# A change to a kernel

A Trainium2 kernel in raw Bass. Each change is traced through the code before it is run; then its result is given, and at the end why.

## The inputs

The reference program's inputs, by name, type and shape:

~~~text
x: float32 [4, 512, 512]
ctx_512: float32 [4, 512, 128]
L0_xattn_W_k: float32 [128, 128]
L0_xattn_b_k: float32 [128]
L0_xattn_ln_gamma: float32 [512]
L0_xattn_ln_beta: float32 [512]
L0_ffn_Wg: float32 [8, 512]
L0_ffn_W1: float32 [8, 352, 512]
L0_ffn_W2: float32 [8, 352, 512]
L0_ffn_W3: float32 [8, 512, 352]
~~~

## The kernel

This version passes the check below. Parts that the changes do not touch are left out, as marked.

~~~python
from contextlib import ExitStack
import numpy as np
import concourse.bass as bass
from concourse import mybir
ALU = mybir.AluOpType
ACT = mybir.ActivationFunctionType
F32, F16, BF16, I32, U32 = mybir.dt.float32, mybir.dt.float16, mybir.dt.bfloat16, mybir.dt.int32, mybir.dt.uint32
AX = mybir.AxisListType
P = 128
B, N, D = 4, 512, 512
C = 128
E, H = 8, 352
T = B * N
TPB = N // P
G = T // P
DC = D // P
HCH = [(0, 128), (128, 128), (256, 96)]
HC = len(HCH)
TOPK = 2
NT = (TOPK * T + E * (P - 1)) // P
NQ = NT + 1
ROW = D + E
XEPS, SEPS = 1e-5, 1e-6
NTHR = T // P
W12N, W3N = DC * 2 * H, HC * D
WH = W12N // 2
XAHEAD = 8
FIRST = -3
W3_ORDER = (4, 5, 6, 7, 0, 1, 2, 3)
PAIRS = E // 2
W3_LOAD_SLOT = (11, 12, 13, 14, 14, 15, 15, 16)
WARM_GATHER = 20
WARM_ROWS = 10
WARM_SLOT = 8
WARM_LATE = 8
WARM_LAST = 8
WARM_END = 10
WARM_TURN = 5
WARM_RANK = 3
WARM_START = 55
PART = (0, G - TPB, G)
GROUPS = ((0, 4), (4, 4), (8, 4), (12, 4))
NG = len(GROUPS)
TABLES = ((0, 0, 4), (1, 4, 4), (2, 8, 4), (3, 12, 2), (3, 14, 2))
COLS = TPB * TOPK
NUMBERED = 1
SPLIT = 13
ROOT = float(0x5F3759DF)
NSCALE = 2.0 ** 10
WSCALE = 2.0 ** 15
def wait(eng, sem, value):
    if isinstance(value, int) and value <= 0:
        return
    eng.wait_ge(sem, value)
def build(nc, x, xT, ctxT, wkT, bk, gamma, beta, wgT, w12, w3, out):
    ctx = ExitStack()
    with ctx:
        def sb(name, shape, dt=F32):
            return ctx.enter_context(nc.sbuf_tensor(name, shape, dt))
        def sem(name):
            return ctx.enter_context(nc.semaphore(name))
        bank = [ctx.enter_context(nc.psum_tensor(f"bank{i}", [P, 512], F32)) for i in range(8)]
        n_table = nc.dram_tensor("n_table", [T, ROW], F32, kind="Internal").ap()
        Wp = sb("Wp", [P, (E + 1) * 2 * W12N], F16)
        W3 = sb("W3", [P, E * W3N])
        wst = [Wp[:, (e + 1) * 2 * W12N:(e + 2) * 2 * W12N].bitcast(F32) for e in range(E)]
        stage = sb("stage", [P, DC * N + T])
        w3p = [stage[:, o:o + W3N].bitcast(F16) for o in (0, DC * N)]
        xT_s = stage[:, 0:DC * N]
        ctx_s = stage[:, DC * N:DC * N + T]
        wjunk = Wp[:, 0:WH].bitcast(BF16)
        x_s = [W3[:, g * D:(g + 1) * D] if g < G - TPB else stage[:, DC * N + (g - G + TPB) * D:DC * N + (g - G + TPB + 1) * D]
               for g in range(G)]
        wk_s = sb("wk_s", [P, C])
# ... lines 75 to 87 left out
        x1_s = sb("x1_s", [P, 2, D])
        n_s = sb("n_s", [P, 2, D])
        n_t = [n_s[:, 0, :], n_s[:, 1, :], x1_s[:, 0, :], x1_s[:, 1, :]]
        nT_s = sb("nT_s", [P, 2, D])
        junk = sb("junk", [P, D])
# ... lines 93 to 119 left out
        w3sh = sb("w3sh", [P, E])
        w3sc = sb("w3sc", [P, E])
        w3rec = sb("w3rec", [P, E])
        yinv = sb("yinv", [P, E])
# ... lines 124 to 173 left out
        tok16 = sb("tok16", [P, G, TOPK], F16)
        tfree = sb("tfree", [P, 2 * NQ])
        gidx = sb("gidx", [P, NQ], U32)
        sidx = sb("sidx", [P, NQ], U32)
        ecol = sb("ecol", [P, NQ])
        ecoli = sb("ecoli", [P, NQ], I32)
        half_kb = P * COLS // 2
        oh_r, oh_c = [[v.bitcast(F16).rearrange("p (r c) -> p r c", c=COLS) for v in homes] for homes in (
            (xT_s[:, 0:half_kb], xT_s[:, half_kb:2 * half_kb], kv_s[:, :], oT_s[:, :]),
            (xT_s[:, 2 * half_kb:3 * half_kb], xT_s[:, 3 * half_kb:4 * half_kb], kvg_s[:, :], kvj_s[:, :, :].rearrange("p a n -> p (a n)")))]
        cmp_t = beta_s[:, 0:NQ * E].rearrange("p (t e) -> p t e", e=E)
        zrow = prod_s
        w3junk = lwork[:, 0:W3N].bitcast(BF16)
        ng = [ng_s[:, k, :] for k in range(3)]
        nTm = [v[:, :].bitcast(F16) for v in (kvg_s, kv_s)]
        act_a = [L_s[:, k, 0:H] for k in range(2)]
        hid = [x1_s[:, k, 0:H] for k in range(2)]
        hT = [n_s[:, k, 0:HC * P].bitcast(F16).rearrange("p (k c m) -> p k (c m)", k=2, m=P) for k in range(2)]
        ym = [oT_s[:, :], kvj_s[:, :, :].rearrange("p a n -> p (a n)")]
        wm = sb("wm", [P, 2 * E])
        s_const = sem("s_const")
        s_key = sem("s_key")
        s_bk = sem("s_bk")
        s_gam = sem("s_gam")
        s_beta = sem("s_beta")
        s_cin = sem("s_cin")
        s_ctx1 = sem("s_ctx1")
        s_zst = sem("s_zst")
        s_xT = sem("s_xT")
        s_xl = [sem(f"s_xl{g}") for g in range(G)]
        s_w = [sem(f"s_wl{i}") for i in range(E)]
        s_w3 = [sem(f"s_w3_{i}") for i in range(E)]
        s_wq, s_wqp, s_wsum, s_wmax, s_wsh, s_wrs, s_wsc, s_wrec, s_winv = [
            sem(n) for n in ("s_wq", "s_wqp", "s_wsum", "s_wmax", "s_wsh", "s_wrs", "s_wsc", "s_wrec", "s_winv")]
        s_hi, s_lo = sem("s_hi"), sem("s_lo")
        s_w3q, s_w3qp, s_w3s, s_w3sh, s_w3r, s_w3sc, s_w3rec, s_yinv, s_yt = [
            sem(n) for n in ("s_w3q", "s_w3qp", "s_w3s", "s_w3sh", "s_w3r", "s_w3sc", "s_w3rec", "s_yinv", "s_yt")]
        s_w3h, s_w3l = sem("s_w3h"), sem("s_w3l")
        s_stn = [sem(f"s_stn{i}") for i in range(4)]
        s_wst = sem("s_wst")
        s_zr = sem("s_zr")
        s_ngam = sem("s_ngam")
        s_kvp, s_kv, s_kneg, s_kvc, s_kvjp, s_kvj = [sem(n) for n in ("s_kvp", "s_kv", "s_kneg", "s_kvc", "s_kvjp", "s_kvj")]
        s_Gp, s_G, s_op, s_o, s_ogp, s_prod, s_mp, s_msq, s_kvg = [
            sem(n) for n in ("s_Gp", "s_G", "s_op", "s_o", "s_ogp", "s_prod", "s_mp", "s_msq", "s_kvg")]
        s_dl, s_ed, s_wd, s_w1, s_w2, s_wi = [sem(n) for n in ("s_dl", "s_ed", "s_wd", "s_w1", "s_w2", "s_wi")]
        s_bn, s_mv, s_va, s_al, s_S, s_T, s_L, s_E, s_ei, s_x1 = [
            sem(n) for n in ("s_bn", "s_mv", "s_va", "s_al", "s_S", "s_T", "s_L", "s_E", "s_ei", "s_x1")]
        s_xn, s_sq, s_vd, s_vr, s_rs, s_n, s_nTp, s_nT, s_scp, s_top, s_ti = [
            sem(n) for n in ("s_xn", "s_sq", "s_vd", "s_vr", "s_rs", "s_n", "s_nTp", "s_nT", "s_scp", "s_top", "s_ti")]
# ... lines 224 to 228 left out
        s_ng = [sem(f"s_ng{i}") for i in range(3)]
        s_mTp, s_mT, s_ml, s_ap, s_a, s_bp, s_h, s_hTp, s_hT, s_hl, s_yp, s_y, s_wm = [
            sem(n) for n in ("s_mTp", "s_mT", "s_ml", "s_ap", "s_a", "s_bp", "s_h", "s_hTp", "s_hT", "s_hl", "s_yp", "s_y", "s_wm")]
        s_d1, s_d2, s_d3 = sem("s_d1"), sem("s_d2"), sem("s_d3")
        s_sct = sem("s_sct")
        NCONST = 21
        def hold(eng, site, *waits):
            for s, v in waits:
                wait(eng, s, v)
            if all(isinstance(v, int) for _, v in waits):
                return
            if eng is nc.vector or eng.engine == nc.vector.engine:
                eng.memset(spare_v[:, site:site + 1], 0.0)
            else:
                eng.tensor_tensor(spare_p[0:1, site:site + 1], half[0:1, :], half[0:1, :], ALU.add)
        def real(b):
            return 0 <= b < B
        def row(g):
            return 0 <= g < G
        def batch_at(s, i, ahead):
            b = (s - i) // TPB + ahead
            return b if (s - i) % TPB == 0 and real(b) else None
        def score_bank(g):
            return bank[2 + g % 3] if g >= SPLIT - 2 else bank[7]
        def turn_bank(g):
            return bank[7] if g >= SPLIT and g % 2 else bank[6]
        def ring_free(eng, q):
            eng.wait_ge(s_eoff, 3)
            eng.wait_ge(s_op, B)
            if q >= 2:
                eng.wait_ge(s_S, G)
        def ybank(t):
            return bank[7] if t % 2 else bank[4]
        block = ctx.enter_context(nc.Block())
        @block.sync
        def _(eng):
            xrows = x.rearrange("(g p) d -> g p d", p=P)
            orows = out[0:T, :].rearrange("(g p) d -> g p d", p=P)
            nrows = n_table.rearrange("(g p) d -> g p d", p=P)
            def load_x(g):
                eng.dma_start(x_s[g], xrows[g]).then_inc(s_xl[g], 16)
            def load_xT(b):
                eng.wait_ge(s_op, b)
                eng.dma_start(xT_s, xT[bass.ds(b, 1)].rearrange("a p n -> p (a n)")).then_inc(s_xT, 16)
            def load_w12(e):
                eng.dma_start(wst[e], w12[e]).then_inc(s_w[e], 16)
            for dst, src in ((ctx_s[:, 0:N], ctxT[:, 0:N]), (wk_s[:, :], wkT)):
                eng.dma_start(dst, src).then_inc(s_key, 16)
            eng.dma_start(bk_s[:, :], bk).then_inc(s_bk, 16)
            eng.dma_start(xT_s, xT[0]).then_inc(s_xT, 16)
# ... lines 279 to 291 left out
            def slot(s):
# ... lines 293 to 302 left out
                if row(s - 1):
                    g = s - 1
                    eng.wait_ge(s_x1, g + 1)
                    eng.dma_start(orows[bass.ds(g, 1)].rearrange("a p d -> (a p) d"), x_s[g]).then_inc(s_xl[g], 16)
                    eng.wait_ge(s_n, g + 1)
                    eng.dma_start(nrows[bass.ds(g, 1), :, 0:D].rearrange("a p d -> (a p) d"), n_t[g % 4]).then_inc(s_stn[g % 4], 16)
            def router_store(part):
                g0, g1 = PART[part], PART[part + 1]
                eng.wait_ge(s_d3, part + 1)
                eng.dma_start(nrows[bass.ds(g0, g1 - g0), :, D:ROW].rearrange("g p k -> p g k"),
                              wrow[:, bass.ds(g0, g1 - g0), :]).then_inc(s_wst, 16)
            for s in range(FIRST, G + 1):
                slot(s)
# ... lines 316 to 321 left out
        def _(eng):
# ... lines 323 to 336 left out
            for dst, step, n, first, mul in ((iota, 1, P, 0, 0), (thr, P, NTHR, 0, 0), (tok1, P, G, 1, 1), (dump1, 0, 1, T + 1, 1),
                                             (ecode, NTHR, E, 0, 0), (epart, 0, E, 0, 1)):
                eng.iota(dst[:, :], [[step, n]], base=first, channel_multiplier=mul,
                         allow_small_or_imprecise_dtypes=True).then_inc(s_const, 1)
            eng.memset(emask[:, :], 1.0).then_inc(s_const, 1)
            eng.memset(mone[:, :], -1.0).then_inc(s_const, 1)
# ... lines 343 to 346 left out
            eng.affine_select(out=emask[:, :], in_=emask[:, :], compare_op=ALU.is_ge, fill=0.0, base=NTHR - 1,
                              pattern=[[NTHR, E]], channel_multiplier=-1).then_inc(s_const, 1)
            def scale(g):
                k = g % 2
                eng.wait_ge(s_va, g + 1)
                wait(eng, s_T, g - 1)
                eng.tensor_tensor(alpha[:, k:k + 1], va[:, k:k + 1], half[:, :], ALU.pow).then_inc(s_al, 1)
            def norm(g):
                k = g % 2
                eng.wait_ge(s_sq, g + 1)
                eng.tensor_tensor(vd[:, k:k + 1], ssq[:, k:k + 1], inv_d[:, :], ALU.mult).then_inc(s_vd, 1)
                eng.wait_ge(s_vd, g + 1)
                eng.tensor_tensor(vr[:, k:k + 1], vd[:, k:k + 1], eps_x[:, :], ALU.add).then_inc(s_vr, 1)
                eng.wait_ge(s_vr, g + 1)
                wait(eng, s_n, g - 1)
                eng.tensor_tensor(rstd[:, k:k + 1], vr[:, k:k + 1], half[:, :], ALU.pow).then_inc(s_rs, 1)
                hold(eng, 0, (s_rs, g + 1), (s_stn[g % 4], 16 * (g // 4)), (s_nTp, g - 3))
                eng.tensor_scalar(n_t[g % 4], x_s[g], xneg[:, k:k + 1], rstd[:, k:k + 1], ALU.add, ALU.mult).then_inc(s_n, 1)
            def gamma_keys(b):
                eng.wait_ge(s_kvc, b + 1)
                wait(eng, s_ngam, 1)
                wait(eng, s_S, TPB * b)
                eng.tensor_tensor(kvg_s[:, :], kv_s[:, :], gam_s[:, :], ALU.mult).then_inc(s_kvg, 1)
            def router_gap(b):
                cols = bass.ds(b * TPB, TPB)
                eng.wait_ge(s_ti, TPB * (b + 1) + 1)
                pair = slice(b % 2 * TPB, (b % 2 + 1) * TPB)
                eng.tensor_tensor(dlt[:, cols], top[:, pair, 1], top[:, pair, 0], ALU.subtract).then_inc(s_dl, 1)
            def router_weights(part):
                g0, g1 = PART[part], PART[part + 1]
                cols = slice(g0, g1)
                eng.wait_ge(s_ed, part + 1)
                eng.tensor_tensor(wden[:, cols], edl[:, cols], ones[:, 0:g1 - g0], ALU.add).then_inc(s_wd, 1)
                eng.wait_ge(s_wd, part + 1)
                w1 = wpair[:, cols, 0:1].rearrange("p g a -> p (g a)")
                w2 = wpair[:, cols, 1:2].rearrange("p g a -> p (g a)")
                eng.tensor_tensor(w1, wden[:, cols], mone[:, 0:1].to_broadcast([P, g1 - g0]), ALU.pow).then_inc(s_w1, 1)
                eng.wait_ge(s_w1, part + 1)
                eng.tensor_tensor(w2, edl[:, cols], w1, ALU.mult).then_inc(s_w2, 1)
            def weights_by_class(part):
                g0, g1 = PART[part], PART[part + 1]
                shape = [P, g1 - g0, E]
                eng.wait_ge(s_oh, (NG - 1, NG)[part])
                eng.wait_ge(s_w1, part + 1)
                eng.tensor_tensor(wrow[:, g0:g1, :], oh[:, g0:g1, 0, :], wpair[:, g0:g1, 0:1].to_broadcast(shape), ALU.mult).then_inc(s_d1, 1)
                eng.wait_ge(s_w2, part + 1)
                eng.tensor_tensor(wsplit[:, g0:g1, :], oh[:, g0:g1, 1, :], wpair[:, g0:g1, 1:2].to_broadcast(shape), ALU.mult).then_inc(s_d2, 1)
                eng.wait_ge(s_d1, part + 1)
                eng.wait_ge(s_d2, part + 1)
                eng.tensor_tensor(wrow[:, g0:g1, :], wrow[:, g0:g1, :], wsplit[:, g0:g1, :], ALU.add).then_inc(s_d3, 1)
# ... lines 397 to 424 left out
            def gather(t):
                if t >= NT:
                    return
                wait(eng, s_mTp, t - 2)
                wait(eng, s_wm, t - 2)
                eng.indirect_dma_start(out=ng[t % 3], out_offset=None, in_=n_table,
                                       in_offset=bass.IndirectOffsetOnAxis(ap=gidx[:, t:t + 1], axis=0)).then_inc(s_ng[t % 3], 16)
            gather(0)
            gather(1)
# ... lines 434 to 437 left out
            def row_weights(t):
                eng.wait_ge(s_ng[t % 3], 16 * (t // 3 + 1))
                eng.wait_ge(s_yinv, 1)
                wait(eng, s_y, t - 1)
                eng.tensor_tensor(wm[:, t % 2 * E:(t % 2 + 1) * E], ng[t % 3][:, D:ROW], yinv[:, :], ALU.mult).then_inc(s_wm, 1)
            for t in range(NT):
# ... lines 444 to 446 left out
                wait(eng, s_sct, 16 * t)
                eng.indirect_dma_start(out=out, out_offset=bass.IndirectOffsetOnAxis(ap=sidx[:, t:t + 1], axis=0),
                                       in_=ym[t % 2], in_offset=None, compute_op=ALU.add).then_inc(s_sct, 16)
        @block.scalar
        def _(eng):
            eng.wait_ge(s_const, 5)
            eng.activation(spare_a[:, 0:1], half[:, :], ACT.Exp)
            def kv_evac(b):
                eng.wait_ge(s_kvp, b + 1)
                wait(eng, s_kvg, b)
                wait(eng, s_kneg, b)
                eng.activation(kv_s[:, :], bank[0][:, :], ACT.Identity, bias=bk_s[:, 0:1], accum_out=ksum[:, 0:1]).then_inc(s_kv, 1)
            def kvj_evac(b):
                eng.wait_ge(s_kvjp, b + 1)
                wait(eng, s_op, b)
                wait(eng, s_Gp, b)
                eng.activation(kvj_s[:, :, :].rearrange("p a n -> p (a n)"), bank[1][:, :], ACT.Copy).then_inc(s_kvj, 1)
            def o_evac(b):
                eng.wait_ge(s_op, b + 1)
                wait(eng, s_S, TPB * b)
                wait(eng, s_prod, b)
                eng.activation(oT_s[:, :], bank[1][:, :], ACT.Copy).then_inc(s_o, 1)
            def scaled(g):
                k = g % 2
                eng.wait_ge(s_S, g + 1)
                eng.wait_ge(s_al, g + 1)
                wait(eng, s_x1, g - 1)
                eng.activation(L_s[:, k, :], bank[2 + g % 3][:, :], ACT.Copy, scale=alpha[:, k:k + 1]).then_inc(s_T, 1)
            def turned(g):
                eng.wait_ge(s_nTp, g + 1)
                eng.wait_ge(s_scp, g + 1)
                eng.activation(nT_s[:, g % 2, :], turn_bank(g)[:, :], ACT.Copy).then_inc(s_nT, 1)
            def weigh(g):
                k = g % 2
                eng.wait_ge(s_L, g + 1)
                wait(eng, s_ei, g - 1)
                eng.activation(L_s[:, k, :], L_s[:, k, :], ACT.Exp, scale=-1.0, bias=lmin[:, k:k + 1],
                               accum_out=esum[:, k:k + 1]).then_inc(s_E, 1)
            def spread(g):
                k = g % 2
                eng.wait_ge(s_xn, g + 1)
                wait(eng, s_vd, g - 1)
                wait(eng, s_sq, g)
                eng.activation(junk[:, :], x_s[g], ACT.Square, bias=xneg[:, k:k + 1],
                               accum_out=ssq[:, k:k + 1]).then_inc(s_sq, 1)
# ... lines 492 to 496 left out
                    scaled(s + 1)
                if 0 <= s + 3 < 2 * E:
                    squares((s + 3) // 2, (s + 3) % 2)
                b = batch_at(s, 2, 2)
                if b is not None:
                    kv_evac(b)
                b = batch_at(s, 3, 2)
                if b is not None:
                    kvj_evac(b)
                if row(s - 1):
                    spread(s - 1)
                if row(s + 1):
                    weigh(s + 1)
                b = batch_at(s, 0, 1)
                if b is not None:
                    o_evac(b)
            def w3_square(k):
                e = W3_ORDER[2 * k]
                eng.wait_ge(s_w3[e], 16)
                eng.wait_ge(s_w3[e + 1], 16)
                wait(eng, s_w3q, k)
                eng.wait_ge(s_x1, G)
                eng.activation(w3junk[:, :], W3[:, e * W3N:(e + 2) * W3N], ACT.Square, accum_out=w3sq[:, e // 2:e // 2 + 1]).then_inc(s_w3q, 1)
            def number(q):
                eng.wait_ge(s_ohp, q + 1)
                for i in range(TPB):
                    cols = slice(i * TOPK, (i + 1) * TOPK)
                    eng.activation(oh_r[q][:, :, cols], oh_r[q][:, :, cols], ACT.Copy,
                                   scale=tok1[:, q * TPB + i:q * TPB + i + 1]).then_inc(s_ohn, 1)
            def router_exp(part):
                g0, g1 = PART[part], PART[part + 1]
                eng.wait_ge(s_dl, g1 // TPB)
                eng.activation(edl[:, g0:g1], dlt[:, g0:g1], ACT.Exp).then_inc(s_ed, 1)
            def squares(k, h):
                eng.wait_ge(s_w[k], 16)
                wait(eng, s_wq, 2 * k + h)
                eng.activation(wjunk, wst[k][:, h * WH:(h + 1) * WH], ACT.Square,
                               accum_out=wsq[:, k, h:h + 1]).then_inc(s_wq, 1)
            def w12_high(k, h):
                if k >= E:
                    return
                eng.wait_ge(s_wsc, 1)
                if k == 0:
                    eng.wait_ge(s_wq, 2 * E)
                wait(eng, s_lo, 2 * k - 1)
                eng.activation(Wp[:, 2 * k * W12N + h * WH:2 * k * W12N + (h + 1) * WH], wst[k][:, h * WH:(h + 1) * WH],
                               ACT.Copy, scale=wscale[:, k:k + 1]).then_inc(s_hi, 1)
            def weight_loads(n):
                for e in [e for e, at in zip(W3_ORDER, W3_LOAD_SLOT) if at == n]:
                    if e < TPB:
                        for g in range(e * W3N // D, (e + 1) * W3N // D):
                            eng.wait_ge(s_xl[g], 32)
                        eng.wait_ge(s_n, (e + 1) * W3N // D)
                    eng.dma_start(W3[:, e * W3N:(e + 1) * W3N], w3[e]).then_inc(s_w3[e], 16)
            eng.wait_ge(s_bk, 16)
            kv_evac(0)
            kvj_evac(0)
            o_evac(0)
            for s in range(FIRST, G + 1):
                slot(s)
            turned(G - 3)
            turned(G - 2)
            router_exp(0)
            turned(G - 1)
            number(0)
            w3_square(0)
            router_exp(1)
            w3_square(1)
            w12_high(0, 0)
            w12_high(0, 1)
            eng.activation(spare_a[:, 1:2], half[:, :], ACT.Silu)
            w3_square(2)
            w3_square(3)
            def mT_evac(t):
                if t < NT:
                    eng.wait_ge(s_mTp, t + 1)
                    wait(eng, s_bp, t - 1)
                    eng.activation(nTm[t % 2][:, 0:D], bank[5][:, :], ACT.Copy, scale=NSCALE).then_inc(s_mT, 1)
            def w3_high(t, e, c):
                if t < NT:
                    wait(eng, s_yp, t - 1)
                    eng.activation(w3p[t % 2][:, c * D:(c + 1) * D], W3[:, bass.ds(e * W3N + c * D, D)], ACT.Copy,
                                   scale=w3sc[:, bass.ds(e, 1)]).then_inc(s_w3h, 1)
            def tile(t):
                r, e = t % 2, None
                if t > 0:
                    before = eng.value_load(ecoli[0:1, t - 1:t], min_val=0, max_val=E - 1)
                if t < NT:
                    e = eng.value_load(ecoli[0:1, t:t + 1], min_val=0, max_val=E - 1)
                    eng.wait_ge(s_ap, t + 1)
                    wait(eng, s_h, t - 1)
                    eng.activation(act_a[r], bank[r][:, 0:H], ACT.Silu, scale=winv[:, bass.ds(e, 1)]).then_inc(s_a, 1)
                if t > 0:
                    eng.wait_ge(s_hTp, t)
                    wait(eng, s_yp, t - 2)
                    eng.activation(hT[1 - r][:, 0, :], bank[6][:, 0:HC * P], ACT.Copy).then_inc(s_hT, 1)
                if t == 0:
                    mT_evac(1)
                    eng.wait_ge(s_w3sc, 1)
                w3_high(t, e, 0)
                if t > 0:
                    w12_high(t + 1, 1)
                w3_high(t, e, 1)
                if t > 0:
                    mT_evac(t + 1)
                w3_high(t, e, 2)
                w12_high(t + 2, 0)
                if t > 0:
                    eng.wait_ge(s_yp, t)
                    eng.wait_ge(s_wm, t)
                    wait(eng, s_sct, 16 * (t - 2))
                    eng.activation(ym[1 - r], ybank(t - 1)[:, :], ACT.Copy, scale=wm[:, bass.ds(before + (1 - r) * E, 1)]).then_inc(s_y, 1)
            eng.wait_ge(s_et, 1)
            eng.wait_ge(s_tab, len(TABLES))
            eng.wait_ge(s_winv, 2)
            for g in range(G - TPB, G):
                eng.wait_ge(s_xl[g], 32)
            mT_evac(0)
            w12_high(1, 0)
            w12_high(1, 1)
            for t in range(NT + 1):
                tile(t)
        @block.vector
        def _(eng):
            def centre_keys(b):
                eng.wait_ge(s_kv, b + 1)
                eng.tensor_scalar(kneg[:, :], ksum[:, :], -1.0 / N, None, ALU.mult).then_inc(s_kneg, 1)
                eng.wait_ge(s_kneg, b + 1)
                eng.tensor_scalar(kv_s[:, :], kv_s[:, :], kneg[:, 0:1], None, ALU.add).then_inc(s_kvc, 1)
            def gram_copy(b):
                eng.wait_ge(s_Gp, b + 1)
                wait(eng, s_ogp, b)
                eng.tensor_scalar(G_s[:, :], bank[0][:, 0:C], 1.0 / N, None, ALU.mult).then_inc(s_G, 1)
            def square_in(b):
                eng.wait_ge(s_ogp, b + 1)
                eng.wait_ge(s_o, b + 1)
                wait(eng, s_mp, b)
                eng.tensor_tensor(prod_s[:, :], bank[0][:, :], oT_s[:, :], ALU.mult).then_inc(s_prod, 1)
            def mean_square(b):
                eng.wait_ge(s_mp, b + 1)
                eng.tensor_scalar(msq[:, :], bank[1][:, 0:TPB], N * SEPS * XEPS, None, ALU.add).then_inc(s_msq, 1)
            def x_stats(g):
                k = g % 2
                eng.wait_ge(s_xl[g], 16)
                eng.bn_stats(bn[:, k, :], x_s[g]).then_inc(s_bn, 1)
                hold(eng, 3, (s_bn, g + 1))
                eng.bn_aggr(mv[:, k, :], bn[:, k, :]).then_inc(s_mv, 1)
            def scale_in(g):
                b, i, k = g // TPB, g % TPB, g % 2
                eng.wait_ge(s_mv, g + 1)
                eng.wait_ge(s_msq, b + 1)
                wait(eng, s_al, g - 1)
                eng.tensor_scalar(va[:, k:k + 1], mv[:, k, 1:2], N * SEPS, msq[:, i:i + 1], ALU.mult, ALU.add).then_inc(s_va, 1)
            def classes(q):
                g0, m = GROUPS[q]
                i0 = g0 % TPB
                eng.wait_ge(s_ti, g0 + m + 1)
                eng.tensor_copy(ids[:, g0:g0 + m, :], topi[:, i0:i0 + m, 0:2]).then_inc(s_wi, 1)
                eng.wait_ge(s_wi, q + 1)
                eng.tensor_tensor(oh[:, g0:g0 + m, :, :], ids[:, g0:g0 + m, :, None].to_broadcast([P, m, TOPK, E]),
                                  iota[:, None, None, 0:E].to_broadcast([P, m, TOPK, E]), ALU.is_equal).then_inc(s_oh, 1)
            def class_sums(q):
                g0, m = GROUPS[q]
                eng.wait_ge(s_oh, q + 1)
                with nc.allow_low_precision(reason="whole numbers up to 8"):
                    eng.tensor_reduce(csum[:, q, :], oh[:, g0:g0 + m, :, :].rearrange("p g k e -> p e (g k)"), AX.X, ALU.add).then_inc(s_cs, 1)
# ... lines 663 to 680 left out
            def ring(j):
                q, g0, m = TABLES[j]
                i0 = g0 % TPB * TOPK
                return oh_r[q][:, :, i0:i0 + m * TOPK], oh_c[q][:, :, i0:i0 + m * TOPK], slice(g0 * TOPK, (g0 + m) * TOPK)
            def compare(j):
                by_row, by_tile, cols = ring(j)
                q, _, m = TABLES[j]
                shape = [P, P, m * TOPK]
                ring_free(eng, q)
                eng.wait_ge(s_rqf, 2 * q + 1)
                eng.tensor_tensor(by_row, steps8[:, :, 0:shape[2]], rf[:, None, cols].to_broadcast(shape), ALU.is_equal).then_inc(s_ohp, 1)
                eng.wait_ge(s_rqf, 2 * q + 2)
                eng.tensor_tensor(by_tile, steps8[:, :, 0:shape[2]], qf[:, None, cols].to_broadcast(shape), ALU.is_equal).then_inc(s_ohc, 1)
            def number(j):
                by_row, _, cols = ring(j)
                _, g0, m = TABLES[j]
                eng.wait_ge(s_ohp, j + 1)
                eng.tensor_tensor(by_row, by_row, tok16[:, g0:g0 + m, :].rearrange("p g k -> p (g k)")[:, None, :].to_broadcast(
                    [P, P, m * TOPK]), ALU.mult).then_inc(s_ohr, 1)
            def weight_sums():
                eng.wait_ge(s_wqp, 1)
                eng.tensor_reduce(wsum[:, :], bank[1][:, 0:2 * E].rearrange("p (e h) -> p e h", h=2), AX.X, ALU.add).then_inc(s_wsum, 1)
                eng.wait_ge(s_wsum, 1)
                eng.tensor_tensor(wsum[:, :], wsum[:, :], guard[:, :], ALU.max).then_inc(s_wmax, 1)
                eng.wait_ge(s_wmax, 1)
                eng.tensor_scalar(wsh[:, :].bitcast(I32), wsum[:, :].bitcast(I32), 1, None, ALU.arith_shift_right).then_inc(s_wsh, 1)
                eng.wait_ge(s_wsh, 1)
                eng.tensor_scalar(wrs[:, :].bitcast(I32), wsh[:, :].bitcast(I32), -1.0, ROOT, ALU.mult, ALU.add).then_inc(s_wrs, 1)
            def weight_scale():
                eng.wait_ge(s_wrs, 1)
                eng.tensor_scalar(wscale[:, :], wrs[:, :], WSCALE, None, ALU.mult).then_inc(s_wsc, 1)
                eng.tensor_scalar(winvh[:, :], wrs[:, :], 2.0 ** 7 / (WSCALE * NSCALE), None, ALU.mult).then_inc(s_winv, 1)
                eng.reciprocal(wrec[:, :], wrs[:, :]).then_inc(s_wrec, 1)
                eng.wait_ge(s_wrec, 1)
                eng.tensor_scalar(winv[:, :], wrec[:, :], 1.0 / (WSCALE * NSCALE), None, ALU.mult).then_inc(s_winv, 1)
            def w12_low(k, h):
                if k >= E:
                    return
                eng.wait_ge(s_hi, 2 * k + h + 1)
                wait(eng, s_lo, 2 * k)
                cols = slice(h * WH, (h + 1) * WH)
                high = Wp[:, 2 * k * W12N:(2 * k + 1) * W12N]
                low = Wp[:, (2 * k + 1) * W12N:(2 * k + 2) * W12N]
                eng.scalar_tensor_tensor(low[:, cols], wst[k][:, cols], wscale[:, k:k + 1], high[:, cols],
                                         ALU.mult, ALU.subtract).then_inc(s_lo, 1)
            def least(g):
                k = g % 2
                hold(eng, 4, (s_T, g + 1), (s_E, g - 1))
                eng.tensor_tensor_reduce(L_s[:, k, :], L_s[:, k, :], beta_s[:, :], 1.0, 3.0e38, ALU.add, ALU.min,
                                         lmin[:, k:k + 1]).then_inc(s_L, 1)
# ... lines 731 to 741 left out
            def chosen(g):
                b, i = g // TPB, g % TPB
                eng.wait_ge(s_scp, g + 3)
                wait(eng, s_dl, b - 1)
                eng.max(top[:, g % (2 * TPB), :], score_bank(g)[:, 0:E]).then_inc(s_top, 1)
                eng.wait_ge(s_top, g + 1)
                eng.max_index(topi[:, i, :], top[:, g % (2 * TPB), :], score_bank(g)[:, 0:E]).then_inc(s_ti, 1)
# ... lines 749 to 789 left out
            eng.tensor_copy(eoff[:, :, :], ecode[:, None, :].to_broadcast([P, TPB, E])).then_inc(s_eoff, 1)
            eng.tensor_tensor(espread[:, :], epart[:, :], ecode[:, :], ALU.subtract).then_inc(s_esp, 1)
            eng.wait_ge(s_esp, 1)
            eng.tensor_tensor_reduce(espread[:, :], espread[:, :], emask[:, :], 1.0, 0.0, ALU.mult, ALU.add, jcol[:, :]).then_inc(s_jcol, 1)
# ... lines 794 to 820 left out
            def then(ins):
                steps[0] += 1
                ins.then_inc(s_r, 1)
                eng.wait_ge(s_r, steps[0])
# ... lines 825 to 828 left out
            then(eng.tensor_tensor_scan(tend[:, :], ntile[:, :], zero8[:, :], 0.0, ALU.add, ALU.add))
            then(eng.tensor_tensor(start[:, :], tend[:, :], ntile[:, :], ALU.subtract))
            eng.wait_ge(s_jcol, 1)
            then(eng.tensor_tensor_reduce(espread[:, :], start[:, :], emask[:, :], 1.0, 0.0, ALU.mult, ALU.add, qstart[:, :]))
            eng.tensor_scalar(sel[:, :], iota[:, 0:NQ], jcol[:, 0:1], qstart[:, 0:1], ALU.subtract, ALU.is_equal).then_inc(s_sel, 1)
            eng.wait_ge(s_tab, len(TABLES))
            eng.tensor_copy(tabT[:, :], bank[5][:, 0:P]).then_inc(s_tabT, 1)
# ... lines 836 to 841 left out
            then(eng.tensor_reduce(ecol[:, :], cmp_t, AX.X, ALU.add))
            then(eng.tensor_scalar(ecol[:, :], ecol[:, :], float(E - 1), None, ALU.min))
            eng.tensor_copy(ecoli[:, :], ecol[:, :]).then_inc(s_et, 1)
            def w3_sums():
                eng.wait_ge(s_w3qp, 1)
                eng.tensor_tensor(w3sum[:, :].rearrange("p (k a) -> p k a", a=2), bank[4][:, 0:PAIRS, None].to_broadcast([P, PAIRS, 2]),
                                  guard[:, :].rearrange("p (k a) -> p k a", a=2), ALU.max).then_inc(s_w3s, 1)
            def w3_scale():
                eng.wait_ge(s_w3s, 1)
                eng.tensor_scalar(w3sh[:, :].bitcast(I32), w3sum[:, :].bitcast(I32), 1, None, ALU.arith_shift_right).then_inc(s_w3sh, 1)
                eng.wait_ge(s_w3sh, 1)
                eng.tensor_scalar(w3rs[:, :].bitcast(I32), w3sh[:, :].bitcast(I32), -1.0, ROOT, ALU.mult, ALU.add).then_inc(s_w3r, 1)
                eng.wait_ge(s_w3r, 1)
                eng.tensor_scalar(w3sc[:, :], w3rs[:, :], WSCALE, None, ALU.mult).then_inc(s_w3sc, 1)
            def y_scale():
                eng.reciprocal(w3rec[:, :], w3rs[:, :]).then_inc(s_w3rec, 1)
                eng.wait_ge(s_winv, 2)
                eng.scalar_tensor_tensor(yinv[:, :], winv[:, :], 2.0 ** 28, winv[:, :], ALU.mult, ALU.mult).then_inc(s_yt, 1)
                eng.wait_ge(s_yt, 1)
                eng.wait_ge(s_w3rec, 1)
                eng.tensor_tensor(yinv[:, :], yinv[:, :], w3rec[:, :], ALU.mult).then_inc(s_yinv, 1)
            def w3_low(t, e, c):
                r = t % 2
                eng.wait_ge(s_w3h, HC * t + c + 1)
                eng.scalar_tensor_tensor(w3p[r][:, W3N + c * D:W3N + (c + 1) * D], W3[:, bass.ds(e * W3N + c * D, D)],
                                         w3sc[:, bass.ds(e, 1)], w3p[r][:, c * D:(c + 1) * D], ALU.mult, ALU.subtract).then_inc(s_w3l, 1)
            def low_rows(t):
                if t < NT:
                    eng.wait_ge(s_mT, t + 1)
                    eng.scalar_tensor_tensor(nTm[t % 2][:, D:2 * D], bank[5][:, :], NSCALE, nTm[t % 2][:, 0:D], ALU.mult,
                                             ALU.subtract).then_inc(s_ml, 1)
            def tile(t):
                r = t % 2
                if t < NT:
                    e = eng.value_load(ecoli[0:1, t:t + 1], min_val=0, max_val=E - 1)
                if t > 0:
                    w12_low(t + 1, 0)
                    eng.wait_ge(s_hT, t)
                    eng.tensor_tensor(hT[1 - r][:, 1, :], bank[6][:, 0:HC * P], hT[1 - r][:, 0, :], ALU.subtract).then_inc(s_hl, 1)
                if t < NT:
                    if t == 0:
                        low_rows(1)
                    w3_low(t, e, 0)
                    eng.wait_ge(s_a, t + 1)
                    eng.wait_ge(s_bp, t + 1)
                    wait(eng, s_hTp, t - 1)
                    eng.scalar_tensor_tensor(hid[r], bank[2 + r][:, 0:H], winvh[:, bass.ds(e, 1)], act_a[r], ALU.mult, ALU.mult).then_inc(s_h, 1)
                    if t > 0:
                        low_rows(t + 1)
                        w12_low(t + 1, 1)
                    w3_low(t, e, 1)
                    w3_low(t, e, 2)
                    if t == 0:
                        y_scale()
            eng.wait_ge(s_et, 1)
            w12_low(0, 0)
            w12_low(0, 1)
            low_rows(0)
            w3_sums()
            w3_scale()
            w12_low(1, 0)
            w12_low(1, 1)
            for t in range(NT + 1):
                tile(t)
        @block.tensor
        def _(eng):
            tabled = []
            wide = steps8[:, :, :].rearrange("p a c -> p (a c)")[:, 0:3 * P]
            def warm(moving, times, home=5):
                for _ in range(times):
                    eng.matmul(bank[home][:, P:P + moving.shape[-1]], ones16[:, :], moving, start=home != 5 or not tabled, stop=True,
                               skip_group_check=True)
            def rank(q):
                g0, m = GROUPS[q]
                eng.wait_ge(s_eoff, 3)
                eng.wait_ge(s_oh, q + 1)
                wait(eng, s_cs, q)
                eng.wait_ge(s_prod, B)
                wait(eng, s_pick, q)
                eng.matmul(bank[0][:, 0:m * E], ones16[:, :], eoff[:, 0:m, :].rearrange("p a e -> p (a e)"), start=True, stop=False)
                for a in range(m):
                    for earlier in range(q):
                        eng.matmul(bank[0][:, a * E:(a + 1) * E], ones16[:, :], csum[:, earlier, :], start=False, stop=False,
                                   skip_group_check=True)
                    for k in range(TOPK):
                        if a > 0:
                            eng.matmul(bank[0][:, a * E:m * E], ones16[:, :], oh[:, g0:g0 + m - a, k, :], start=False, stop=False,
                                       skip_group_check=True)
                for k in range(TOPK):
                    mm = eng.matmul(bank[0][:, 0:m * E], below[:, :], oh[:, g0:g0 + m, k, :], start=False, stop=(k == TOPK - 1))
                mm.then_inc(s_rank, 1)
            def counts():
                eng.wait_ge(s_wsum, 1)
                eng.wait_ge(s_cs, NG)
                for q in range(NG):
                    mm = eng.matmul(bank[1][:, 0:E], ones16[:, :], csum[:, q, :], start=(q == 0), stop=(q == NG - 1))
                mm.then_inc(s_cntp, 1)
            def table(j):
                q, g0, m = TABLES[j]
                i0 = g0 % TPB * TOPK
                if j < NUMBERED:
                    eng.wait_ge(s_ohn, TPB * (j + 1))
                else:
                    eng.wait_ge(s_ohr, j - NUMBERED + 1)
                eng.wait_ge(s_ohc, j + 1)
                for c in range(i0, i0 + m * TOPK):
                    mm = eng.matmul(bank[5][:, 0:P], oh_c[q][:, :, c], oh_r[q][:, :, c], start=(j == 0 and c == 0),
                                    stop=(j == len(TABLES) - 1 and c == i0 + m * TOPK - 1), skip_group_check=True)
                tabled.append(j)
                mm.then_inc(s_tab, 1)
            def keys(b):
                wait(eng, s_prod, b)
                eng.matmul(bank[0][:, :], wk_s[:, :], ctx_s[:, bass.ds(b * N, N)], start=True, stop=True).then_inc(s_kvp, 1)
            def turn_keys(b):
                eng.wait_ge(s_kvc, b + 1)
                wait(eng, s_msq, b)
                for c in range(TPB):
                    mm = eng.transpose(bank[1][:, c * C:(c + 1) * C], kv_s[:, c * P:(c + 1) * P], ident[:, :])
                mm.then_inc(s_kvjp, 1)
            def gram(b):
                eng.wait_ge(s_kvj, b + 1)
                eng.wait_ge(s_kv, b + 1)
                for c in range(TPB):
                    mm = eng.matmul(bank[0][:, 0:C], kvj_s[:, c, :], kvj_s[:, c, :], start=(c == 0), stop=(c == TPB - 1))
                mm.then_inc(s_Gp, 1)
            def outs(b):
                eng.wait_ge(s_xT, 16 * (b + 1))
                eng.wait_ge(s_kvj, b + 1)
                for c in range(DC):
                    mm = eng.matmul(bank[1][:, :], kvj_s[:, c, :], xT_s[:, c * N:(c + 1) * N], start=(c == 0), stop=(c == DC - 1))
                mm.then_inc(s_op, 1)
            def gram_outs(b):
                eng.wait_ge(s_G, b + 1)
                eng.wait_ge(s_o, b + 1)
                eng.matmul(bank[0][:, :], G_s[:, :], oT_s[:, :], start=True, stop=True).then_inc(s_ogp, 1)
            def squares(b):
                eng.wait_ge(s_prod, b + 1)
                for i in range(TPB):
                    mm = eng.matmul(bank[1][:, i:i + 1], prod_s[:, i * P:(i + 1) * P], ones[:, 0:1], start=True, stop=True)
                mm.then_inc(s_mp, 1)
            def sims(g):
                b, i = g // TPB, g % TPB
                eng.wait_ge(s_o, b + 1)
                eng.wait_ge(s_kvg, b + 1)
                wait(eng, s_T, g - 2)
                eng.matmul(bank[2 + g % 3][:, :], oT_s[:, i * P:(i + 1) * P], kvg_s[:, :], start=True, stop=True).then_inc(s_S, 1)
            def turn_n(g):
                eng.wait_ge(s_n, g + 1)
                wait(eng, s_nT, g - 1 if g > SPLIT else g)
                if g == SPLIT:
                    eng.wait_ge(s_ti, g - 1)
                for c in range(DC):
                    mm = eng.transpose(turn_bank(g)[:, c * P:(c + 1) * P], n_t[g % 4][:, c * P:(c + 1) * P], ident[:, :])
                mm.then_inc(s_nTp, 1)
            def weight_norms():
                eng.wait_ge(s_msq, B)
                eng.wait_ge(s_wq, 2 * E)
                eng.matmul(bank[1][:, 0:2 * E], ones[:, :], wsq[:, :, :].rearrange("p e h -> p (e h)"), start=True, stop=True).then_inc(s_wqp, 1)
            def router(g):
                eng.wait_ge(s_nT, g + 1)
                if score_bank(g) is bank[7]:
                    eng.wait_ge(s_ti, g + 1)
                else:
                    eng.wait_ge(s_T, G)
                    if g > SPLIT:
                        eng.wait_ge(s_ti, g - 1)
                for c in range(DC):
                    mm = eng.matmul(score_bank(g)[:, 0:E], nT_s[:, g % 2, c * P:(c + 1) * P], wg_s[:, c, :], start=(c == 0), stop=(c == DC - 1))
                mm.then_inc(s_scp, 1)
            def slot(s):
                b = batch_at(s, 1, 1)
# ... lines 1013 to 1083 left out
            eng.wait_ge(s_tabT, 1)
            eng.matmul(bank[6][:, 0:NQ], tabT[:, :], sel[:, :], start=True, stop=True).then_inc(s_gp, 1)
            warm(oh[:, :, :, :].rearrange("p g k e -> p (g k e)"), WARM_GATHER, 7)
            def turn_rows(t):
                if t < NT:
                    eng.wait_ge(s_ng[t % 3], 16 * (t // 3 + 1))
                    wait(eng, s_ml, t)
                    for c in range(DC):
                        mm = eng.transpose(bank[5][:, c * P:(c + 1) * P], ng[t % 3][:, c * P:(c + 1) * P], ident[:, :])
                    mm.then_inc(s_mTp, 1)
            def up(e, which, r):
                for c in range(DC):
                    n_high, n_low = [nTm[r][:, k * D + c * P:k * D + (c + 1) * P] for k in range(2)]
                    w_high, w_low = [Wp[:, bass.ds(e * (2 * W12N) + (k * W12N + (which * DC + c) * H), H)] for k in range(2)]
                    for k, (n_, w_) in enumerate(((n_high, w_high), (n_high, w_low), (n_low, w_high))):
                        mm = eng.matmul(bank[2 * which + r][:, 0:H], n_, w_, start=(c == 0 and k == 0),
                                        stop=(c == DC - 1 and k == 2))
                return mm
            def tile(t):
                r = t % 2
                if t < NT:
                    e = eng.value_load(ecoli[0:1, t:t + 1], min_val=0, max_val=E - 1)
                    eng.wait_ge(s_ml, t + 1)
                    if t < E:
                        eng.wait_ge(s_lo, 2 * t + 1)
                    wait(eng, s_a, t - 1)
                    up(e, 0, r).then_inc(s_ap, 1)
                if t == 0:
                    turn_rows(1)
                if t > 0:
                    eng.wait_ge(s_h, t)
                    wait(eng, s_hl, t - 1)
                    for c, (h0, n) in enumerate(HCH):
                        mm = eng.transpose(bank[6][0:n, c * P:(c + 1) * P], hid[1 - r][:, h0:h0 + n], ident[:, :])
                    mm.then_inc(s_hTp, 1)
                if t < NT:
                    wait(eng, s_h, t - 1)
                    if t < E:
                        eng.wait_ge(s_lo, 2 * t + 2)
                    up(e, 1, r).then_inc(s_bp, 1)
                if t > 0:
                    turn_rows(t + 1)
                    eng.wait_ge(s_w3l, HC * t)
                    eng.wait_ge(s_hl, t)
                    wait(eng, s_y, t - 2)
                    for c, (h0, n) in enumerate(HCH):
                        h_high, h_low = [hT[1 - r][0:n, k, c * P:(c + 1) * P] for k in range(2)]
                        w_high, w_low = [w3p[1 - r][0:n, k * W3N + c * D:k * W3N + (c + 1) * D] for k in range(2)]
                        for k, (h_, w_) in enumerate(((h_high, w_high), (h_low, w_high), (h_high, w_low))):
                            mm = eng.matmul(ybank(t - 1)[:, :], h_, w_, start=(c == 0 and k == 0),
                                            stop=(c == HC - 1 and k == 2))
                    mm.then_inc(s_yp, 1)
            eng.wait_ge(s_idx, 2)
            turn_rows(0)
            warm(oh[:, :, :, :].rearrange("p g k e -> p (g k e)"), WARM_ROWS, 7)
            eng.wait_ge(s_w3q, PAIRS)
            eng.wait_ge(s_ti, G + 1)
            eng.matmul(bank[4][:, 0:PAIRS], ones[:, :], w3sq[:, :], start=True, stop=True).then_inc(s_w3qp, 1)
            eng.wait_ge(s_et, 1)
            for t in range(NT + 1):
                tile(t)
def kernel(x, ctx_512, L0_xattn_W_k, L0_xattn_b_k, L0_xattn_ln_gamma, L0_xattn_ln_beta, L0_ffn_Wg, L0_ffn_W1, L0_ffn_W2, L0_ffn_W3):
    import concourse.bacc as bacc
    from concourse.bass_utils import run_bass_kernel_spmd
    def chunks(a):
        return np.ascontiguousarray(a.reshape(-1, P, a.shape[-1]).transpose(1, 0, 2))
    x = np.asarray(x)
    w1, w2, w3 = np.asarray(L0_ffn_W1), np.asarray(L0_ffn_W2), np.asarray(L0_ffn_W3)
    w12 = np.stack([w1.transpose(0, 2, 1), w2.transpose(0, 2, 1)], axis=2)
    w3t = w3.transpose(0, 2, 1)
    arrays = {
        "x": np.ascontiguousarray(x.reshape(T, D)),
# ... lines 1156 to 1162 left out
        "w12": np.stack([chunks(w12[e].reshape(D, 2 * H)).reshape(P, DC, 2, H).transpose(0, 2, 1, 3).reshape(P, DC * 2 * H) for e in range(E)]),
        "w3": np.stack([chunks(np.concatenate([w3t[e], np.zeros((HC * P - H, D), w3t.dtype)])).reshape(P, W3N) for e in range(E)]),
    }
    nc = bacc.Bacc("TRN2", target_bir_lowering=False, num_devices=1, dynamic_dma_scratch_size=8192)
    aps = [nc.dram_tensor(f"in_{k}", v.shape, F32, kind="ExternalInput").ap() for k, v in arrays.items()]
    out = nc.dram_tensor("out_0", [T + P, D], F32, kind="ExternalOutput").ap()
    build(nc, *aps, out)
    r = run_bass_kernel_spmd(nc, [{f"in_{k}": v for k, v in arrays.items()}], core_ids=[0])
    return r.results[0]["out_0"][:T].reshape(B, N, D)
~~~

## The check

Each version is built for the chip and then run in the instruction-level simulator with its race detector on. The run must end, and the outputs must be finite and agree with the reference within bounds. A version can fail by a data race, a semaphore race, a deadlock, NaN or inf, wrong values, a read of memory that it has not written, or a refusal by the build. The simulator fills memory that was never written with NaN and refuses most reads of bytes that still belong to an earlier tile.

## Change 1, to the kernel above

~~~diff
--- before.py
+++ after.py
@@ -28,6 +28,7 @@
 FIRST = -3
 W3_ORDER = (4, 5, 6, 7, 0, 1, 2, 3)
 PAIRS = E // 2
+FLOAT = 6
 W3_LOAD_SLOT = (11, 12, 13, 14, 14, 15, 15, 16)
 WARM_GATHER = 20
 WARM_ROWS = 10
@@ -189,6 +190,7 @@
         act_a = [L_s[:, k, 0:H] for k in range(2)]
         hid = [x1_s[:, k, 0:H] for k in range(2)]
         hT = [n_s[:, k, 0:HC * P].bitcast(F16).rearrange("p (k c m) -> p k (c m)", k=2, m=P) for k in range(2)]
+        hF = [n_s[:, k, HC * P:(HC + 1) * P] for k in range(2)]
         ym = [oT_s[:, :], kvj_s[:, :, :].rearrange("p a n -> p (a n)")]
         wm = sb("wm", [P, 2 * E])
         s_const = sem("s_const")
@@ -202,7 +204,8 @@
         s_xT = sem("s_xT")
         s_xl = [sem(f"s_xl{g}") for g in range(G)]
         s_w = [sem(f"s_wl{i}") for i in range(E)]
-        s_w3 = [sem(f"s_w3_{i}") for i in range(E)]
+        s_w3 = [sem(f"s_w3_{i}") for i in range(PAIRS)]
+        s_hf = sem("s_hf")
         s_wq, s_wqp, s_wsum, s_wmax, s_wsh, s_wrs, s_wsc, s_wrec, s_winv = [
             sem(n) for n in ("s_wq", "s_wqp", "s_wsum", "s_wmax", "s_wsh", "s_wrs", "s_wsc", "s_wrec", "s_winv")]
         s_hi, s_lo = sem("s_hi"), sem("s_lo")
@@ -257,6 +260,10 @@
             eng.wait_ge(s_op, B)
             if q >= 2:
                 eng.wait_ge(s_S, G)
+        def split_chunks(t):
+            return HC - 1 if t < FLOAT else HC
+        def w3_count(t):
+            return sum(split_chunks(j) for j in range(t + 1))
         def ybank(t):
             return bank[7] if t % 2 else bank[4]
         block = ctx.enter_context(nc.Block())
@@ -512,8 +519,7 @@
                     o_evac(b)
             def w3_square(k):
                 e = W3_ORDER[2 * k]
-                eng.wait_ge(s_w3[e], 16)
-                eng.wait_ge(s_w3[e + 1], 16)
+                eng.wait_ge(s_w3[e // 2], 16 * 2)
                 wait(eng, s_w3q, k)
                 eng.wait_ge(s_x1, G)
                 eng.activation(w3junk[:, :], W3[:, e * W3N:(e + 2) * W3N], ACT.Square, accum_out=w3sq[:, e // 2:e // 2 + 1]).then_inc(s_w3q, 1)
@@ -547,7 +553,7 @@
                         for g in range(e * W3N // D, (e + 1) * W3N // D):
                             eng.wait_ge(s_xl[g], 32)
                         eng.wait_ge(s_n, (e + 1) * W3N // D)
-                    eng.dma_start(W3[:, e * W3N:(e + 1) * W3N], w3[e]).then_inc(s_w3[e], 16)
+                    eng.dma_start(W3[:, e * W3N:(e + 1) * W3N], w3[e]).then_inc(s_w3[e // 2], 16)
             eng.wait_ge(s_bk, 16)
             kv_evac(0)
             kvj_evac(0)
@@ -589,18 +595,25 @@
                 if t > 0:
                     eng.wait_ge(s_hTp, t)
                     wait(eng, s_yp, t - 2)
-                    eng.activation(hT[1 - r][:, 0, :], bank[6][:, 0:HC * P], ACT.Copy).then_inc(s_hT, 1)
+                    n = split_chunks(t - 1) * P
+                    if t - 1 < FLOAT:
+                        eng.activation(hF[1 - r], bank[6][:, n:n + P], ACT.Copy, scale=w3sc[:, bass.ds(before, 1)]).then_inc(s_hf, 1)
+                    eng.activation(hT[1 - r][:, 0, 0:n], bank[6][:, 0:n], ACT.Copy).then_inc(s_hT, 1)
                 if t == 0:
                     mT_evac(1)
+                    w12_high(2, 0)
                     eng.wait_ge(s_w3sc, 1)
                 w3_high(t, e, 0)
                 if t > 0:
                     w12_high(t + 1, 1)
+                if 0 < t < FLOAT:
+                    mT_evac(t + 1)
                 w3_high(t, e, 1)
+                if t >= FLOAT:
+                    mT_evac(t + 1)
+                    w3_high(t, e, 2)
                 if t > 0:
-                    mT_evac(t + 1)
-                w3_high(t, e, 2)
-                w12_high(t + 2, 0)
+                    w12_high(t + 2, 0)
                 if t > 0:
                     eng.wait_ge(s_yp, t)
                     eng.wait_ge(s_wm, t)
@@ -862,7 +875,7 @@
                 eng.tensor_tensor(yinv[:, :], yinv[:, :], w3rec[:, :], ALU.mult).then_inc(s_yinv, 1)
             def w3_low(t, e, c):
                 r = t % 2
-                eng.wait_ge(s_w3h, HC * t + c + 1)
+                eng.wait_ge(s_w3h, w3_count(t - 1) + c + 1)
                 eng.scalar_tensor_tensor(w3p[r][:, W3N + c * D:W3N + (c + 1) * D], W3[:, bass.ds(e * W3N + c * D, D)],
                                          w3sc[:, bass.ds(e, 1)], w3p[r][:, c * D:(c + 1) * D], ALU.mult, ALU.subtract).then_inc(s_w3l, 1)
             def low_rows(t):
@@ -877,11 +890,15 @@
                 if t > 0:
                     w12_low(t + 1, 0)
                     eng.wait_ge(s_hT, t)
-                    eng.tensor_tensor(hT[1 - r][:, 1, :], bank[6][:, 0:HC * P], hT[1 - r][:, 0, :], ALU.subtract).then_inc(s_hl, 1)
+                    n = split_chunks(t - 1) * P
+                    eng.tensor_tensor(hT[1 - r][:, 1, 0:n], bank[6][:, 0:n], hT[1 - r][:, 0, 0:n], ALU.subtract).then_inc(s_hl, 1)
                 if t < NT:
                     if t == 0:
                         low_rows(1)
-                    w3_low(t, e, 0)
+                        w3_sums()
+                        w3_scale()
+                    else:
+                        w3_low(t, e, 0)
                     eng.wait_ge(s_a, t + 1)
                     eng.wait_ge(s_bp, t + 1)
                     wait(eng, s_hTp, t - 1)
@@ -889,16 +906,17 @@
                     if t > 0:
                         low_rows(t + 1)
                         w12_low(t + 1, 1)
+                    else:
+                        w3_low(t, e, 0)
                     w3_low(t, e, 1)
-                    w3_low(t, e, 2)
+                    if t >= FLOAT:
+                        w3_low(t, e, 2)
                     if t == 0:
                         y_scale()
             eng.wait_ge(s_et, 1)
             w12_low(0, 0)
             w12_low(0, 1)
             low_rows(0)
-            w3_sums()
-            w3_scale()
             w12_low(1, 0)
             w12_low(1, 1)
             for t in range(NT + 1):
@@ -1113,6 +1131,7 @@
                 if t > 0:
                     eng.wait_ge(s_h, t)
                     wait(eng, s_hl, t - 1)
+                    wait(eng, s_hf, min(t - 1, FLOAT))
                     for c, (h0, n) in enumerate(HCH):
                         mm = eng.transpose(bank[6][0:n, c * P:(c + 1) * P], hid[1 - r][:, h0:h0 + n], ident[:, :])
                     mm.then_inc(s_hTp, 1)
@@ -1123,15 +1142,22 @@
                     up(e, 1, r).then_inc(s_bp, 1)
                 if t > 0:
                     turn_rows(t + 1)
-                    eng.wait_ge(s_w3l, HC * t)
+                    eng.wait_ge(s_w3l, w3_count(t - 1))
                     eng.wait_ge(s_hl, t)
                     wait(eng, s_y, t - 2)
-                    for c, (h0, n) in enumerate(HCH):
+                    split = split_chunks(t - 1)
+                    for c, (h0, n) in enumerate(HCH[:split]):
                         h_high, h_low = [hT[1 - r][0:n, k, c * P:(c + 1) * P] for k in range(2)]
                         w_high, w_low = [w3p[1 - r][0:n, k * W3N + c * D:k * W3N + (c + 1) * D] for k in range(2)]
                         for k, (h_, w_) in enumerate(((h_high, w_high), (h_low, w_high), (h_high, w_low))):
                             mm = eng.matmul(ybank(t - 1)[:, :], h_, w_, start=(c == 0 and k == 0),
                                             stop=(c == HC - 1 and k == 2))
+                    if split < HC:
+                        eng.wait_ge(s_hf, t)
+                        n = HCH[split][1]
+                        before = eng.value_load(ecoli[0:1, t - 1:t], min_val=0, max_val=E - 1)
+                        mm = eng.matmul(ybank(t - 1)[:, :], hF[1 - r][0:n, :], W3[0:n, bass.ds(before * W3N + split * D, D)],
+                                        start=False, stop=True)
                     mm.then_inc(s_yp, 1)
             eng.wait_ge(s_idx, 2)
             turn_rows(0)
~~~

### Trace

1. Hunks in order.
 - `FLOAT = 6`: constant for the first six tiles.
 - `hF[k] = n_s[:, k, 384:512]`: fp32 buffer.
 - `s_w3` goes from 8 semaphores to 4; `s_hf` is new.
 - `split_chunks`, `w3_count`: helpers.
 - `w3_square`: one wait for 32. `weight_loads`: increments `s_w3[e // 2]`.
 - Scalar `tile`: writes `hF` from bank 6, narrows the `hT` copy, reorders `w12_high` and `mT_evac`, drops `w3_high(t, e, 2)` for t < 6.
 - Vector: new `s_w3h` count, narrowed subtract, `w3_sums`/`w3_scale` moved into tile 0, `w3_low` moved or dropped.
 - Tensor: wait on `s_hf`, new `s_w3l` count, fp32 matmul of `hF` with `W3`.

2. Shared load semaphore. Order 4,5,6,7,0,1,2,3 gives pairs (4,5)→`s_w3[2]`, (6,7)→3, (0,1)→0, (2,3)→1. Can 32 be met by a partial landing? Each DMA adds at most 16, so 32 requires both in full. The Trainium skill warns that an intermediate value says nothing about which bytes landed when DMAs share a semaphore; no printed line waits for an intermediate value here. Closed by `wait_ge(s_w3[e // 2], 16 * 2)`.

3. Bytes of `hF`. `hT[k]` is `n_s[:, k, 0:384]` as fp16, 768 elements = 2×3×128. `hF[k]` takes fp32 columns 384 to 511, so they are disjoint. Both lie in the row that n_t 12 and 13 used last; the stores read whole rows, and the transposes reading them are finished before the tiles. The gather's waits on those stores are in left-out lines, but `hT` already writes the same rows behind the same `s_hTp`, so the same order covers `hF`.

4. Scalar write of `hF`. It reads `bank[6][:, 256:384]`. The transpose for c=2 writes only partitions 0:96 there. Are partitions 96:128 unwritten? `turn_bank` transposes filled all 128 partitions and 512 columns of bank 6 earlier, so the bytes are finite; the matmul uses `hF[..][0:96]` only. `scale=w3sc[:, before]` is read first in tile 1, after tile 0's `wait_ge(s_w3sc, 1)`. PSUM read and SBUF write are legal for ScalarE.

5. Reuse of `hF`. Tile t writes slot (t-1)%2, last read by the y matmul of tile t-3, issued in iteration t-2 and counted `s_yp` = t-2. `wait(eng, s_yp, t - 2)` stands before the write. For t=3 it waits for 1, which is y of tile 0. Correct.

6. Bank 6. Scalar reads it for `hF`, then `hT`; ScalarE is strict FIFO, and vector reads after `s_hT >= t`, whose instruction follows the `hF` one. The next transpose (iteration t) waits `s_hl >= t-1` and `s_hf >= min(t-1, 6)`. `s_hf` is incremented in iterations 1..6, six times; t=7 asks 6, t=39 asks 6. Satisfied.

7. `s_w3h` counts. Scalar gives 2 per tile for t=0..5, 3 afterwards. Vector waits `w3_count(t-1)+c+1`: t=0: `w3_count(-1)` = 0, so 1, 2; t=5: 11, 12; t=6: 13, 14, 15; t=7: 16. All match. `s_w3l` follows the same numbers: PE iteration 1 waits 2, iteration 6 waits 12, iteration 7 waits 15. NT = 5112//128 = 39; iteration 39 waits 12+33·3 = 111, equal to the total.

8. Order of `w12_high`. Before the tiles: (0,0),(0,1),(1,0),(1,1). Tile 0: (2,0). Tile 1: (2,1),(3,0). The sequence is unchanged, so `s_hi >= 2k+h+1` keeps its meaning. Does the earlier (2,0) overwrite a live `wst[1]`? It lies in the first half of `wst[1]`, and `wait(eng, s_lo, 3)` demands `w12_low(1,0)` done.

9. Cycle in tile 0? Scalar: silu, `mT_evac(1)` (needs PE `turn_rows(1)`, after `up(e,0)`), `w12_high(2,0)` (needs `s_lo` 3, vector before its tiles), then `s_w3sc`. Vector: `low_rows(1)` needs `s_mT` 2, already given; `w3_sums` needs `s_w3qp`, given before PE's tiles; `w3_scale` releases scalar. `s_bp` needs only `s_lo` 2. Then `w3_low(0,...)` follows `s_w3h`. No cycle.

10. Cycle in tile 3? Scalar `mT_evac(4)` needs `s_mTp` 5: PE needs `s_h` 3, `s_hf` 2, `s_lo` 8 and `s_ml` 4. Vector tile 2 gives `s_h` 3, `low_rows(3)` and `w12_low(3,1)`; scalar tile 2 gave `s_hi` 8. Vector tile 3 needs `s_hi` 9, given by scalar `w12_high(4,0)` at tile 2. Scalar's next `w12_high(5,0)` needs `s_lo` 9, from vector's first act in tile 3. Closed.

11. Moved `w3_sums` reads bank 4. PE next writes bank 4 in iteration 1, after `s_w3l >= 2`, which vector raises after that read. `up` uses banks 0 to 3. `w3_low` reads `w3sc` on the engine that wrote it; the Trainium skill says same-engine reads need a wait, and `s_w3h` comes only after scalar passed `s_w3sc`. `w3rs` is covered by `s_w3r`. `hid` reads `winvh` behind `s_a`, which scalar raises after `s_winv >= 2`.

12. PE fp32 matmul. `hF[0:96,128]` and `W3[0:96, 512]` are both fp32 SBUF, starting at partition 0, output 512 fp32 in one bank. Largest offset 7·1536+1024+512 = 12288 = E·W3N, in bounds. Is W3 landed? PE waited `s_w3q >= PAIRS`, and each square waited for its pair. `s_hf >= t` orders the stationary operand. `start=False` follows the group's first fp16 `start=True`, and `stop=True` appears once. `before` is loaded after `s_et`; the index is t-1, the tile being finished.

13. Value. Split chunks give h·(W3·w3sc); the new one gives (h·w3sc)·W3 in fp32. Same scale, so `yinv` stays right. Chunk 2 has 96 real rows. From tile 6, `w3p` chunk 2, `hT` columns 256:384 and their low parts are all written before use (`n` = 384, `w3_high(t, e, 2)`).

14. No fault survives. The riskiest new access is PE reading `hF` and raw `W3`; `wait_ge(s_hf, t)` and the earlier `wait_ge(s_w3q, PAIRS)` close it. Residual doubt lies in left-out lines that might use `s_w3` or `n_s`. The forecast is a pass.

Verdict before the run: it passes the check (chance of passing: 88 in 100).

### Result

The version passed the check. It also gave the right result on a Trainium2 chip.

## Why change 1 passed

A near version failed with a data race:

~~~text
PsumBankConflict: PSUM bank conflict (core 0): DVE READ(bank6) and the earlier Activation READ(bank6) both use PSUM bank 6, partitions 0-31, and nothing orders them: the earlier instruction is Activation instruction #125 and engine DVE is only synchronized with Activation instructions through #124.
Prior Instruction I-1468 : ACT Activation out=[dt.float32@n_s_set+384:[[1024, 128], [1, 128]]] in=[dt.float32@bank6_set+256:[[512, 128], [1, 128]], 0, dt.float32@w3sc_set:R[Activation_tmp_1466][[8, 128], [1, 1]], 0] func=ActivationFunctionType.Copy  update:S[s_hf]++1
[cut]
~~~

From that version to this one:

~~~diff
--- before.py
+++ after.py
@@ -597,7 +597,7 @@
                     wait(eng, s_yp, t - 2)
                     n = split_chunks(t - 1) * P
-                    eng.activation(hT[1 - r][:, 0, 0:n], bank[6][:, 0:n], ACT.Copy).then_inc(s_hT, 1)
                     if t - 1 < FLOAT:
                         eng.activation(hF[1 - r], bank[6][:, n:n + P], ACT.Copy, scale=w3sc[:, bass.ds(before, 1)]).then_inc(s_hf, 1)
+                    eng.activation(hT[1 - r][:, 0, 0:n], bank[6][:, 0:n], ACT.Copy).then_inc(s_hT, 1)
                 if t == 0:
                     mT_evac(1)
~~~

The easiest place to break is bank 6 in iterations 1 to 6, where two ScalarE instructions now read it: columns 256 to 383 into `hF`, then columns 0 to 255 into `hT`. VectorE then reads the same bank after only `eng.wait_ge(s_hT, t)`; it never waits on `s_hf`. The order is right because the `hF` activation is issued first and the `hT` activation, which raises `s_hT`, second. The Trainium skill's PSUM page calls the ScalarE queue strict FIFO, so reaching `s_hT` covers both reads.

The near version issued `hT` first. Its `s_hT` increment released VectorE while the `hF` read was still unordered. The message shows this pair: the earlier instruction is Activation #125, writing `n_s_set+384` from `bank6_set+256` and updating `s_hf`, while DVE is synchronized only through #124, likely the `hT` copy. The columns are disjoint, but the rule goes by bank and quadrant, and two reads count. The rule is in the message and on the same PSUM page, which gives error 1004 and wrong data for colliding reads on trn2. The near version on a chip was not run.

TensorE's next write to bank 6 is held by `wait(eng, s_hl, t - 1)` and `wait(eng, s_hf, min(t - 1, FLOAT))`.

The trace in hindsight. The forecast was right. Step 6 decided it: the `hF` read precedes the `hT` read on ScalarE, and VectorE follows `s_hT`, exactly the order the near version lacked. The counts recompute: NT = 39, `w3_count(38)` = 12 + 99 = 111, `s_hf` ends at 6, and the largest W3 column is 10752 + 1536 = 12288. Step 3 leaned partly on left-out gather waits, and step 14 kept open whether left-out lines use `s_w3` or `n_s`. The result settles both for this check, and the chip run gave the right result.

To carry over. When a second read of a PSUM bank is added on one engine, check that what another engine waits for covers the last of those reads, even if the columns are disjoint and both sides only read.
